# A change to a kernel

A Trainium2 kernel in raw Bass. Each change is traced through the code before it is run; then its result is given, and at the end why.

## The inputs

The reference program's inputs, by name, type and shape:

~~~text
x: float32 [2, 256, 256]
ctx_1024: float32 [2, 4096, 256]
mask_BxS2_bk0: bool [2, 4096]
mask_BxS2_ik0: int32 [2, 4096]
L0_xattn_Wq: float32 [256, 256]
L0_xattn_bq: float32 [256]
L0_xattn_Wk: float32 [256, 256]
L0_xattn_bk: float32 [256]
L0_xattn_Wv: float32 [256, 256]
L0_xattn_bv: float32 [256]
L0_xattn_Wo: float32 [256, 256]
L0_xattn_bo: float32 [256]
L0_attn_scale1: float32 [256]
L0_attn_scale2: float32 [256]
L0_attn_gamma: float32 [256]
L0_attn_qkv_w: float32 [768, 256]
L0_attn_proj_w: float32 [256, 256]
L0_attn_proj_b: float32 [256]
L0_attn_conv1_w: float32 [512, 256]
L0_attn_conv1_b: float32 [512]
L0_attn_conv2_w: float32 [256, 512]
L0_attn_conv2_b: float32 [256]
L0_ffn_w1_w: float32 [1024, 256]
L0_ffn_w1_s: float32 [1024]
L0_ffn_w2_w: float32 [1024, 256]
L0_ffn_w2_s: float32 [1024]
L0_ffn_h1_w: float32 [1024, 1024]
L0_ffn_h1_s: float32 [1024]
L0_ffn_h2_w: float32 [1024, 1024]
L0_ffn_h2_s: float32 [1024]
L0_ffn_w3_w: float32 [256, 1024]
L0_ffn_w3_s: float32 [256]
L1_xattn_Wq: float32 [256, 256]
L1_xattn_bq: float32 [256]
L1_xattn_Wk: float32 [256, 256]
L1_xattn_bk: float32 [256]
L1_xattn_Wv: float32 [256, 256]
L1_xattn_bv: float32 [256]
L1_attn_Wq: float32 [256, 256]
L1_attn_Wk: float32 [256, 256]
L1_attn_Wv: float32 [256, 256]
L1_attn_gamma: float32 [1]
L1_ffn_gate_w: float32 [8, 256]
L1_ffn_w_gate: float32 [8, 128, 256]
L1_ffn_w_up: float32 [8, 128, 256]
L1_ffn_w_down: float32 [8, 256, 128]
L2_xattn_Wq: float32 [256, 256]
L2_xattn_bq: float32 [256]
L2_xattn_Wk: float32 [256, 256]
L2_xattn_bk: float32 [256]
L2_xattn_Wv: float32 [256, 256]
L2_xattn_bv: float32 [256]
L2_attn_W_k: float32 [256, 256]
L2_attn_W_v: float32 [256, 256]
L2_attn_W_o: float32 [256, 256]
L2_ffn_router_w: float32 [256, 8]
L2_ffn_router_b: float32 [8]
L2_ffn_routed_w1: float32 [8, 256, 128]
L2_ffn_routed_w3: float32 [8, 256, 128]
L2_ffn_routed_w2: float32 [8, 128, 256]
L2_ffn_shared_w1: float32 [2, 256, 128]
L2_ffn_shared_w3: float32 [2, 256, 128]
L2_ffn_shared_w2: float32 [2, 128, 256]
L3_xattn_q_w: float32 [256, 256]
L3_xattn_q_b: float32 [256]
L3_xattn_k_w: float32 [256, 256]
L3_xattn_k_b: float32 [256]
L3_xattn_v_w: float32 [256, 256]
L3_xattn_v_b: float32 [256]
L3_attn_Wq: float32 [256, 256]
L3_attn_Wk: float32 [256, 256]
L3_attn_Wv: float32 [512, 256]
L3_attn_Wg: float32 [512, 256]
L3_attn_Wo: float32 [256, 512]
L3_attn_gnorm_w: float32 [128]
L3_ffn_wq: float32 [256, 256]
L3_ffn_bq: float32 [256]
L3_ffn_wk: float32 [256, 256]
L3_ffn_bk: float32 [256]
L3_ffn_wv: float32 [256, 256]
L3_ffn_bv: float32 [256]
L3_ffn_wo: float32 [256, 256]
L3_ffn_bo: float32 [256]
L3_ffn_ln1_g: float32 [256]
L3_ffn_ln1_b: float32 [256]
L3_ffn_ln2_g: float32 [256]
L3_ffn_ln2_b: float32 [256]
L3_ffn_wr: float32 [256, 8]
L3_ffn_w1: float32 [8, 256, 1024]
L3_ffn_b1: float32 [8, 1024]
L3_ffn_w2: float32 [8, 1024, 256]
L3_ffn_b2: float32 [8, 256]
~~~

## The kernel

This version passes the check below. Parts that the changes do not touch are left out, as marked.

~~~python
import itertools
from contextlib import ExitStack
import numpy as np
import concourse.bass as bass
from concourse import mybir
ALU = mybir.AluOpType
ACT = mybir.ActivationFunctionType
F32 = mybir.dt.float32
BF16 = mybir.dt.bfloat16
U8 = mybir.dt.uint8
I32 = mybir.dt.int32
AX = mybir.AxisListType.X
# ... lines 13 to 43 left out
        for name, cols in entries:
# ... lines 45 to 48 left out
WHERE, SPAN, TOTAL = places()
class Silent:
    def then_inc(self, *a):
        return self
# ... lines 53 to 61 left out
    def inc(self, what, *point, by=1):
        what = f"{self.name}_{what}"
        self.count[what] = self.count.get(what, 0) + by
        assert self.at.get(point, (what,))[0] == what, point
        self.latest = self.at[point] = (what, self.count[what])
        return self.semaphore(what), by
# ... lines 68 to 71 left out
    def wait_ge(self, *points):
        need = {}
        for p in points:
            if p is None:
                continue
            what, value = self.at.get(p, (None, 0))
            assert what or type(self.e) is Silent, p
            if value > max(self.seen.get(what, 0), need.get(what, 0)):
                need[what] = value
        for what, value in need.items():
            self.seen[what] = value
            self.e.wait_ge(self.semaphore(what), value)
    def wait_last(self):
        what, value = self.latest
# ... lines 86 to 88 left out
class Banks:
    def __init__(self, has):
        self.has, self.busy, self.rings = has, {}, []
    def ring(self, *slots):
        self.rings.append(Ring(self, slots))
        return self.rings[-1]
# ... lines 95 to 98 left out
    def of(self, *use):
        return self.has.get(use, (0, 1))
class Ring:
    def __init__(self, banks, slots):
        self.banks, self.slots, self.i = banks, slots, 0
    def take(self, use, *gone):
        slot = self.slots[self.i % len(self.slots)]
        self.i += 1
        before = [p for b in slot for p in self.banks.busy.get(b, ())]
        for b in slot:
            self.banks.busy[b] = gone
        assert self.banks.has.setdefault(use, slot) == slot, use
        return slot[0], before
def mm(te, o, pairs, first=True, final=True):
    n = len(pairs)
    for k, (l, r) in enumerate(pairs):
        last = te.matmul(o, l, r, start=first and k == 0, stop=final and k == n - 1, skip_group_check=True)
    return last
def mat(a, kt):
    return a.rearrange("p (k o) -> p k o", k=kt)
def tok(i):
    return slice(i * 128, i * 128 + 128)
def up8(a):
    return a.unsqueeze(2).to_broadcast([128, 4, 8])
def perceiver(nc, pack, x_in, ctx_n, ctx_t, mask0, mask1, rows9, out):
    with ExitStack() as ctx:
        def sb(name, shape, dt=F32):
            return ctx.enter_context(nc.sbuf_tensor(name, shape, dt))
        PS = ctx.enter_context(nc.psum_tensor("PS", [128, 8, 512], F32))
# ... lines 128 to 134 left out
        AR = sb("AR", [128, 15640])
# ... lines 136 to 143 left out
        def view(base, off, *shape):
            n = int(np.prod(shape))
            a = base[:, off:off + n]
            if len(shape) == 2:
                a = a.rearrange("p (a b) -> p a b", b=shape[1])
            if len(shape) == 3:
                a = a.rearrange("p (a b c) -> p a b c", b=shape[1], c=shape[2])
            if len(shape) == 4:
                a = a.rearrange("p (a b c d) -> p a b c d", b=shape[1], c=shape[2], d=shape[3])
            return a
# ... lines 154 to 156 left out
        def sm(*shape):
            n = int(np.prod(shape))
            a = view(SM, sm_at[0], *shape)
            sm_at[0] += n
            assert sm_at[0] < 1150
            return a
        def placed(stage, base, off, first=None, end=None):
# ... lines 164 to 168 left out
            got = {}
# ... lines 170 to 178 left out
        banks = Banks(has)
        PB = banks.ring((0,), (1,), (2,), (3,), (4,), (5,))
        def bank(*use):
            return PS[:, banks.of(*use)[0], :]
# ... lines 183 to 211 left out
        def norm_act(ac, s, rs, name="h"):
# ... lines 213 to 242 left out
        def turn_out(pr, s, name, dst, which):
            for i in range(which, 4, 2):
                pr.wait_ge((name + "_ps", s, i))
                copy = pr.e.copy if which else pr.e.tensor_copy
# ... lines 247 to 293 left out
        def job_half_pe(pe, ring, kind, n, half):
            cols, pairs, first, final = job_halves(kind, n)[half]
# ... lines 296 to 307 left out
        def job_act(ac, kind, n):
            ps = bank("job", kind, n)
# ... lines 310 to 366 left out
        def begin_act(ac, s, rs, name="h"):
# ... lines 368 to 405 left out
        def xattn(s, W, scale, places, masked):
            sm_begin()
            rs_n, st, mv = sm(4), sm(4, 6), sm(4, 2)
            Wq, Wk, Wv = (mat(W[k], 2) for k in ("Wq", "Wk", "Wv"))
            S = [view(AR, places[k], KEYS) for k in range(2)]
            PT = [view(AR, places[2] + 512 * k, 512) for k in range(4)]
            QT = view(AR, places[2], 2, 512)
            OT, CX = HT, Hf.rearrange("p (k t) -> p k t", k=2)
# ... lines 414 to 418 left out
            def pe_part(pe):
# ... lines 420 to 460 left out
                src, Wf, ready = OT, Wv, [("ot", s, i) for i in range(4)]
                if project:
# ... lines 463 to 467 left out
                    src, Wf, ready = CX, mat(W["Wo"], 2), [("cx", s, m) for m in range(2)]
# ... lines 469 to 508 left out
                        ve.tensor_reduce(mxc[:, i, c:c + 1], o, AX, ALU.max).then_inc(*dv.inc("score", "mxc", s, i, c))
# ... lines 510 to 683 left out
        def dve_1(dv):
# ... lines 685 to 698 left out
            for b2, m in bm:
                ps = bank("km", 1, b2, m)
# ... lines 701 to 708 left out
            for b2, m in bm:
                ps, t = bank("at", 1, b2, m), tmp1[:, b2, m * 256:m * 256 + 256]
# ... lines 711 to 722 left out
                ve.tensor_tensor(y, y, HB1[:, i, :], ALU.add).then_inc(*dv.inc("proj", "yh", 1, i))
# ... lines 724 to 783 left out
        for name, cols in PACK["s2"]:
# ... lines 785 to 835 left out
        def act_2(ac):
# ... lines 837 to 846 left out
            for l in range(2):
                for m in range(8):
                    ac.wait_ge(("l_ps", 2, l, m), *[(f"h{l}", 2, k) for k in range(8)])
                    ae.activation(dst[:, m, :], bank("l", 2, l, m), ACT.Gelu,
                                  scale=W2["h1s" if l == 0 else "h2s"][:, m:m + 1]).then_inc(
# ... lines 852 to 894 left out
        def pe_4(pe):
# ... lines 896 to 910 left out
            for i in range(4):
                b, before = PB.take(("s", 4, i), ("p", 4, i))
                pe.wait_ge(*before, *[(n, 4, m) for n, m in fg4])
                mm(te, PS[:, b, 0:256], [(GT4[:, m, tok(i)], FT4[:, m, (i // 2) * 256:(i // 2) * 256 + 256])
                                         for m in range(2)]).then_inc(*pe.inc("score", "s_ps", 4, i))
# ... lines 916 to 922 left out
        def evict_4(pr, which):
            copy = pr.e.copy if which else pr.e.tensor_copy
            for n, m in fg4[which::2]:
                pr.wait_ge((n + "_ps", 4, m))
                copy((FT4 if n == "f" else GT4)[:, m, :], bank(n, 4, m)).then_inc(*pr.inc("proj", n, 4, m))
            for i in range(which, 4, 2):
                pr.wait_ge(("v_ps", 4, i))
                copy(HV4[:, i, :], bank("v", 4, i)[:, 0:256]).then_inc(*pr.inc("proj", "v", 4, i))
        def turned_4(pr, which):
            copy = pr.e.copy if which else pr.e.tensor_copy
            for i in range(which, 4, 2):
                pr.wait_ge(("pt_ps", 4, i))
                copy(PT4[:, i, :], bank("pt", 4, i)[:, 0:256]).then_inc(*pr.inc("turn", "pt", 4, i))
# ... lines 936 to 959 left out
        def act_4(ac):
# ... lines 961 to 965 left out
            for i in range(4):
                ac.wait_ge(("nb", 4, i))
                ac.e.activation(P4[:, i, :], bank("s", 4, i)[:, 0:256], ACT.Exp, bias=nb4[:, i:i + 1],
                                accum_out=sum4[:, i:i + 1]).then_inc(*ac.inc("exp", "p", 4, i))
# ... lines 970 to 1001 left out
        def logits_dve(dv, s, lg, row=None):
# ... lines 1003 to 1009 left out
        def rows8_pe(pe, s, R):
            b, before = PB.take(("rt", s), ("rt", s))
            pe.wait_ge(*before, ("R", s))
# ... lines 1013 to 1015 left out
        def rows8_dve(dv, s, dst):
            dv.wait_ge(("rt_ps", s))
            dv.e.tensor_copy(dst, PS[0:8, banks.of("rt", s)[0], :]).then_inc(*dv.inc("route", "rt", s))
        ACC = [PS[:, 6 + i // 2, (i % 2) * 256:(i % 2) * 256 + 256] for i in range(4)]
        def experts(s, W, n, n_gated, R, RT, work, gate_first):
# ... lines 1021 to 1025 left out
            ready = lambda e: ("h", s, "gated" if gate_first else "row" if e < n_gated else "up", e)
            def pe_part(pe):
# ... lines 1028 to 1038 left out
                def down(e):
                    pe.wait_ge(ready(e))
                    h = HB[e % 3]
                    for i in range(4):
                        z = te.matmul(ACC[i], h[:, tok(i)], W[f"d{e}"], start=e == 0 and i % 2 == 0, stop=e == n - 1,
                                      skip_group_check=True)
# ... lines 1045 to 1047 left out
                rows8_pe(pe, s, R)
                for e in range(n):
                    if e < n_gated:
                        b, before = PB.take(("rb", s, e), ("rb", s, e))
                        pe.wait_ge(*before, ("rt", s))
                        te.matmul(PS[:, b, :], W["esel"][0:8, e * 128:e * 128 + 128], RT, start=True, stop=True,
                                  skip_group_check=True).then_inc(*pe.inc("expert", "rb_ps", s, e))
# ... lines 1055 to 1084 left out
            def act_part(ac):
                ae = ac.e
                for e in range(n):
                    g, rb = GB[e % 2], RB[e % 2]
                    if e < n_gated:
                        ac.wait_ge(("rb_ps", s, e), row_gone(e - 2) if e > 1 else None)
                        ae.copy(rb, bank("rb", s, e)).then_inc(*ac.inc("expert", "rb", s, e))
# ... lines 1092 to 1099 left out
        s5_rs = sm(4)
        lg5, top5, eq5, m5, oh5 = sm(4, 8), sm(4), sm(4, 8), sm(4), sm(4, 8)
        rw5, R5 = sm(4), sm(4, 8)
# ... lines 1103 to 1112 left out
        def dve_5(dv):
# ... lines 1114 to 1119 left out
            dv.e.tensor_tensor(R5, oh5, up8(rw5), ALU.mult).then_inc(*dv.inc("route", "R", 5))
# ... lines 1121 to 1140 left out
        W7, w7_load = placed("s7", AR, 1810)
# ... lines 1142 to 1148 left out
        def split_r_dve(dv, key, x, r, bias, scale, *points):
            dv.wait_ge(*points)
            dv.e.tensor_scalar(r, x, bias, scale, ALU.add, ALU.mult).then_inc(*dv.inc("split", "r", *key))
        def split_p0_act(ac, key, p, r, *points):
            ac.wait_ge(("r", *key), *points)
            ac.e.copy(p, r).then_inc(*ac.inc("split", "p0", *key))
# ... lines 1155 to 1157 left out
        def split_p1_act(ac, key, p, r):
            ac.wait_ge(("rest", *key))
            ac.e.copy(p, r).then_inc(*ac.inc("split", "p1", *key))
        def split_p2_pool(pl, key, p, r, p1):
            pl.wait_ge(("p1", *key))
            pl.wait_last()
            pl.e.tensor_tensor(p, r, p1, ALU.subtract).then_inc(*pl.inc("split", "p2", *key))
        def split_done(*key):
            return [("p0", *key), ("p1", *key), ("p2", *key)]
        def of_unit(u):
            return u // 4, u % 4, slice((u // 4) * 256, (u // 4) * 256 + 256)
        def head_rows(j):
# ... lines 1170 to 1199 stand in the diff
                            for j in range(4):
                                h = 4 * g + j
                                z = te.matmul(PS[head_rows(j), 6 + u % 2, 0:256], VP[:, 2 * b2 + kt, 17 * h:17 * h + 32],
                                              PT[u % R][:, j, kt * 256:kt * 256 + 256], start=kt == 0, stop=kt == 1,
                                              skip_group_check=True)
# ... lines 1205 to 1242 stand in the diff
                *pl.inc("fill", "vp", s))
            pl.wait_last()
            pl.e.memset(VP[:, :, 272:288], 1.0).then_inc(*pl.inc("fill", "vp", s))
        def values_pe(pe, s, W_):
            for n in range(4):
                b, before = PB.take(("v", s, n), ("v", s, n))
                pe.wait_ge(*before)
# ... lines 1250 to 1255 left out
        def values_dve(dv, s, VP, row=None):
            for n in range(4):
                dv.wait_ge(("v_ps", s, n), ("vp", s))
                p = by_head(bank("v", s, n)[:, 0:256])
                if row is None:
                    dv.e.tensor_copy(by_head(VP[:, n, :]), p).then_inc(*dv.inc("proj", "v", s, n))
                else:
                    dv.e.tensor_tensor(by_head(VP[:, n, :]), p, by_head(row), ALU.add).then_inc(
                        *dv.inc("proj", "v", s, n))
        sm_begin()
# ... lines 1266 to 1279 stand in the diff
            turn_all(pe, 7, "ht", H, "h")
            jobs_pe(pe, "t7")
            for g in range(4):
                b, before = PB.take(("q", 7, g), ("kp", 7, g))
                pe.wait_ge(*before, *ht_all(7), ("w", 7))
                mm(te, PS[:, b, :], [(Wkp7[:, kt, tok(g)], HT[:, kt, :]) for kt in range(2)], True, False).then_inc(
                    *pe.inc("proj", "q_ps", 7, g))
            for g in range(4):
                pe.wait_ge(("sq", 7, g))
                te.matmul(PS[:, banks.of("q", 7, g)[0], :], W7["nsel"], SQ7[:, g, :], start=False, stop=True,
                          skip_group_check=True).then_inc(*pe.inc("proj", "n_ps", 7, g))
# ... lines 1291 to 1305 stand in the diff
            ve = dv.e
            after(dv, 7)
            norm_dve(dv, 7, X, H, xmv, s7_rs, *x_norm(7))
            turn_out(dv, 7, "ht", HT, 0)
            for g in range(4):
                dv.wait_ge(("n_ps", 7, g))
                ve.tensor_scalar(QP7[:, g, :], bank("q", 7, g), W7["rows"][:, 0:1], W7["rows"][:, 1:2], ALU.mult,
                                 ALU.add).then_inc(*dv.inc("proj", "qp", 7, g))
            for g in range(4):
                dv.wait_ge(("bd_ps", 7, g))
                ve.tensor_tensor(BD7[:, g, :], bank("bd", 7, g)[:, 0:128], W7["bd32"], ALU.mult).then_inc(
                    *dv.inc("proj", "bd", 7, g))
            values_dve(dv, 7, VP7)
# ... lines 1319 to 1322 left out
        def act_7(ac):
            begin_act(ac, 7, s7_rs)
            warm(ac, ACT.Exp)
# ... lines 1326 to 1330 left out
            for g in range(4):
                ac.wait_ge(("qp", 7, g))
                ac.e.activation(KP7[:, g, :], bank("q", 7, g), ACT.Identity, scale=W7["rows"][:, 2:3],
                                bias=W7["rows"][:, 3:4]).then_inc(*ac.inc("proj", "kp", 7, g))
# ... lines 1335 to 1337 left out
        def pool_7(pl):
            after(pl, 7)
            ones_pool(pl, 7, VP7)
# ... lines 1341 to 1352 left out
        s8_rs = sm(4)
        lg8 = sm(4, 8)
        top8, eq8, m8, oh8 = sm(4), sm(4, 8), sm(4), sm(4, 8)
        l8, ex8, R8, den8 = sm(4, 8), sm(4, 8), sm(4, 8), sm(4)
        top8b, eq8b, m8b, oh8b = sm(4), sm(4, 8), sm(4), sm(4, 8)
# ... lines 1358 to 1366 left out
        def dve_8(dv):
# ... lines 1368 to 1386 left out
            ve.reciprocal(den8, den8).then_inc(*dv.inc("route", "rden", 8))
            dv.wait_ge(("rden", 8))
            ve.tensor_tensor(R8, R8, up8(den8), ALU.mult).then_inc(*dv.inc("route", "R", 8))
            dve_experts_8(dv)
            dv.end(8)
        def act_8(ac):
            begin_act(ac, 8, s8_rs)
            warm(ac, ACT.Exp)
# ... lines 1395 to 1397 left out
            ac.e.activation(ex8, ex8, ACT.Exp).then_inc(*ac.inc("route", "ex", 8))
# ... lines 1399 to 1417 left out
        s9_rs = sm(4)
        MX9, mxs9, ri9 = sm(2, 2, 2, 4), sm(2, 2, 2), sm(2, 2, 2)
        t9 = sm(2, 2, 16)
# ... lines 1421 to 1423 left out
        M_ROWS = [slice(64 * e, 64 * e + 49) for e in range(2)]
        R_ROWS = [slice(64 * e, 64 * e + 50) for e in range(2)]
# ... lines 1426 to 1435 left out
        AHEAD = 10
# ... lines 1437 to 1492 left out
        def pe_9(pe):
# ... lines 1494 to 1499 left out
            def best(g, e, b, y):
                b2, pr, _ = of_pair(g // 8)
                c = 2 * (g % 4) + y
                return te.matmul(PS[:, b + y, :], QQ9[M_ROWS[e], pr, 0, tok(2 * b2 + g % 8 // 4)],
                                 KM9[g // 8 % 4][M_ROWS[e], c * 512:c * 512 + 512], start=True, stop=True,
                                 skip_group_check=True)
            def score_bank(p, s, e):
                ring = SR9 if 8 * p + s // 2 + AHEAD < 128 else LR9
# ... lines 1508 to 1510 left out
            def score(p, s, e, b, z, rest):
                _, pr, cols = of_pair(p)
# ... lines 1513 to 1516 left out
            def best_beside(g, e, p, s):
# ... lines 1518 to 1522 left out
                z.then_inc(*pe.inc("best", "best_ps", 9, g, e))
                last.then_inc(*pe.inc("score", "st_ps", 9, p, s, 1 - e))
            def both(p, s):
# ... lines 1526 to 1531 left out
                a.then_inc(*pe.inc("score", "st_ps", 9, p, s, 0))
                b.then_inc(*pe.inc("score", "st_ps", 9, p, s, 1))
            def turn_rows(p):
# ... lines 1535 to 1538 left out
                te.transpose(pb[:, 128:256], MM9[:, p % 2, 1, :], IDB9).then_inc(*pe.inc("turned", "row_ps", 9, p))
            def select(n):
                m, kind = n // 2, n % 2
                got = [PB4.take(("sel", kind, 4 * m + k), ("qr" if kind else "qm", 4 * m + k)) for k in range(4)]
                pe.wait_ge(*[p for _, before in got for p in before], ("p0", 9, "q", m), ("p1", 9, "q", m),
# ... lines 1544 to 1569 left out
            for what, n, k in pair_steps():
# ... lines 1571 to 1585 left out
                if what == "mix":
                    p, s = n // 16, n % 16
                    b2, pr, _ = of_pair(p)
# ... lines 1589 to 1595 left out
        def dve_9(dv):
# ... lines 1597 to 1601 left out
            def best(g, e):
# ... lines 1603 to 1608 left out
            def best_rows(p):
                a = p % 2
                to = MM9[:, a].rearrange("p i (e c) -> p e i c", e=2)
                dv.wait_ge(("best", 9, 8 * p + 7, 0), ("best", 9, 8 * p + 7, 1))
                ve.tensor_reduce(mxs9[:, a], MX9[:, a], AX, ALU.max).then_inc(*dv.inc("best", "mxs", 9, p))
                dv.wait_ge(("mxs", 9, p), ("mm", 9), ("row_ps", 9, p - 2) if p > 1 else None)
                ve.tensor_copy(to[:, :, :, 32], mxs9[:, a]).then_inc(*dv.inc("best", "mm_hi", 9, p))
# ... lines 1616 to 1618 left out
            def turn_rows(p):
                _, pr, cols = of_pair(p)
# ... lines 1621 to 1629 left out
            for what, n, k in itertools.chain(start_steps(), pair_steps()):
# ... lines 1631 to 1638 left out
                if what == "finish":
                    b2, pr, _ = of_pair(n)
                    ps = bank("fin", n)[:, 0:68].rearrange("p (i e r) -> p i e r", i=2, e=2)
# ... lines 1642 to 1654 left out
        def act_9(ac):
# ... lines 1656 to 1663 left out
            def exp(p, s, e):
# ... lines 1665 to 1671 left out
            for what, n, k in start_steps():
                if what == "job":
                    job_act(ac, n, k)
                if what == "select":
                    m, kind = n // 2, n % 2
                    for pr in range(4 * m, 4 * m + 4):
                        ps = bank("sel", kind, pr)[0:114, :]
                        ac.wait_ge(("sel_ps", n))
                        if kind:
                            ae.copy(QQ9[0:114, pr, 1, :], ps).then_inc(*ac.inc("proj", "qr", pr))
                        else:
                            ae.activation(QQ9[0:114, pr, 0, :], ps, ACT.Identity, bias=W9["ones2"][0:114, :]).then_inc(
# ... lines 1684 to 1686 left out
            for what, n, k in pair_steps():
# ... lines 1688 to 1694 left out
                if what == "mix" and n % 16 == 15:
                    p = n // 16
                    ac.wait_ge(("mix", 9, p, 15), ("fin_ps", 9, p - 2) if p > 1 else None)
                    ae.copy(CX9[p % 2], PS[:, 7, 0:256]).then_inc(*ac.inc("mixed", "cx", 9, p))
# ... lines 1699 to 1714 left out
        def fetch_m(sp, p, *points):
            b2, pr, _ = of_pair(p)
            to, name = KM9[p % 4], f"km{p % 4}"
            for e in range(2):
                for row, part in ((0, 0), (16, 0), (33, 1)):
                    row += 64 * e
                    sp.wait_ge(*keys_stored(p), *points)
                    sp.e.dma_start(to[row:row + 16], kd9[part, b2, 32 * pr + 16 * e:32 * pr + 16 * e + 16, :]).then_inc(
                        *sp.lands(name, "km", p))
                if pr < 4:
                    sp.wait_ge(("mask_out",))
                    sp.e.dma_start(to[64 * e + 32:64 * e + 33], md9[b2:b2 + 1, :]).then_inc(*sp.lands(name, "km", p))
        def fetch_r(sp, p, *points):
            b2, pr, _ = of_pair(p)
            to, name = KR_9[p % 3], f"kr{p % 3}"
            for e in range(2):
                for row, part in ((0, 0), (16, 1), (34, 2)):
                    row += 64 * e
                    sp.wait_ge(*keys_stored(p), *points)
                    sp.e.dma_start(to[row:row + 16], kd9[part, b2, 32 * pr + 16 * e:32 * pr + 16 * e + 16, :]).then_inc(
                        *sp.lands(name, "kr", p))
                if p < 3:
                    sp.e.dma_start(to[64 * e + 32:64 * e + 34].bitcast(F32), rows9).then_inc(
                        *sp.lands(name, "kr", p))
        def sync_9(sp):
# ... lines 1740 to 1746 left out
            for what, n, k in pair_steps():
# ... lines 1748 to 1756 left out
                if what == "mix" and n // 16 == 7 and n % 4 == 3:
                    q = n % 16 // 4
                    sp.wait_ge(("mix", 9, 7, 4 * q + 3), *[("stored", "v", j) for j in range(16, 32)])
# ... lines 1760 to 1779 left out
        def pe_10(pe):
# ... lines 1781 to 1799 left out
            for b2, h in bh:
                r = slice(64 * (h % 2), 64 * (h % 2) + 64)
                b, before = PB.take(("at", 10, b2, h), ("at", 10, b2, h))
                pe.wait_ge(*before, *[("rot", n) for n in range(4)])
                for j in range(2):
                    z = te.matmul(PS[:, b, j * 256:j * 256 + 256], RK[r, h // 2, tok(2 * b2 + j)],
                                  RQ[r, h // 2, b2 * 256:b2 * 256 + 256], start=True, stop=True, skip_group_check=True)
                z.then_inc(*pe.inc("score", "at_ps", 10, b2, h))
# ... lines 1808 to 1828 left out
        def dve_10(dv):
# ... lines 1830 to 1842 left out
            for b2, h in bh:
                dv.wait_ge(("at_ps", 10, b2, h))
                ve.tensor_tensor(AT10[:, 4 * b2 + h, :].rearrange("p (j t) -> p j t", j=2),
                                 bank("at", 10, b2, h).rearrange("p (j t) -> p j t", j=2), dec10[:, :, h, :],
                                 ALU.mult).then_inc(*dv.inc("score", "at", 10, b2, h))
# ... lines 1848 to 1878 left out
        def turned_out_10(pr, which):
            copy = pr.e.copy if which else pr.e.tensor_copy
            for i in range(which, 4, 2):
                pr.wait_ge(("ot_ps", 10, i))
                copy(OT10[:, :, tok(i)], bank("ot", 10, i).rearrange("p (h t) -> p h t", h=4)).then_inc(
                    *pr.inc("turn", "ot", 10, i))
        def act_10(ac):
# ... lines 1886 to 1890 left out
            for i in range(4):
                ac.wait_ge(("v_ps", 10, i))
                ae.copy(VV[:, i, :], bank("v", 10, i)).then_inc(*ac.inc("proj", "v", 10, i))
# ... lines 1894 to 1921 left out
            sp.wait_ge(*points)
            sp.e.dma_start(ER[e % 4], pack[:, s0:s0 + 4096]).then_inc(*sp.lands(f"expert{e % 4}", "ew", e))
        def sync_10(sp):
            after(sp, 10)
            sp.e.dma_start(*w11_load).then_inc(*sp.lands("w11", "w", 11))
            for e in range(3):
                load_expert(sp, e)
# ... lines 1929 to 1935 stand in the diff
        dn11, GG11 = sm(4), sm(4, 8)
        X1, X2 = view(CNf, 0, 4, 256), view(CNf, 1024, 4, 256)
        QP11, KP11, CTX11 = (view(CNf, 2048 * k, 4, 512) for k in range(1, 4))
        PT11 = [view(CNf, 8192 + 2048 * k, 4, 512) for k in range(3)]
        RC11 = view(CNf, 14336, 2, 256)
        MM11 = view(CNf, 14848, 2, 2, 128)
        o = SPAN["s11"][1]
# ... lines 1943 to 1948 left out
        pe_attend_11, dve_attend_11, act_attend_11 = attention(
            11, QP11, KP11, VP11, CTX11, PT11, RC11, W11["dsel"], 1.0, lambda u: [("mq", 11, u)], free=("mq", 11, 7))
        B11 = banks.ring((0, 1, 2, 3), (4, 5, 6, 7))
# ... lines 1952 to 1974 left out
        def pe_11(pe):
# ... lines 1976 to 1978 left out
            for g in range(4):
                for w, name in ((Wq11, "qp"), (Wk11, "kp")):
# ... lines 1981 to 1985 left out
            for u in range(9):
                if u < 8:
                    b2, g, cols = of_unit(u)
                    b, before = B11.take(("best", 11, u), ("mq", 11, u))
                    pe.wait_ge(*before, ("qp", 11, g), ("kp", 11, g))
                    for i in range(2):
                        for j in range(4):
                            r = head_rows(j)
                            z = te.matmul(PS[:, b + j, i * 256:i * 256 + 256], QP11[r, g, tok(2 * b2 + i)],
# ... lines 1995 to 2001 stand in the diff
            pe_attend_11(pe)
            for i in range(4):
                b, before = PB.take(("y", 11, i), ("x2", i))
                pe.wait_ge(*before, *[("ctx", 11, 4 * (i // 2) + g) for g in range(4)])
                mm(te, PS[:, b, 0:256], [(CTX11[:, g, tok(i)], Wo11[:, g, :]) for g in range(4)]).then_inc(
                    *pe.inc("proj", "y_ps", 11, i))
# ... lines 2008 to 2016 left out
            te.matmul(blocks, TRIU11, M12, start=True, stop=False, skip_group_check=True)
            for n in range(7):
                first = n + 1 if n < 3 else 4 if n == 3 else n + 1
                row = M12[:, n:n + 1, :].to_broadcast([128, 8 - first, 8])
                z = te.matmul(blocks[:, first:8, :], ONES11, row, start=False, stop=n == 6, skip_group_check=True)
            z.then_inc(*pe.inc("proj", "lo_ps", 11))
            for what, e in expert_steps():
                p = e % 2
                if what == "rows":
                    rows8_pe(pe, 11, GG11)
                    pe.wait_ge(("rt", 11), ("x2", 3))
                    for i in range(4):
                        te.matmul(ACC[i], GT11[:, tok(i)], W11["b2"][0:8, :], start=i % 2 == 0, stop=False,
                                  skip_group_check=True).then_inc(*pe.inc("expert", "acc_b", i))
# ... lines 2031 to 2056 left out
                if what == "combine":
                    pe.wait_ge(("gdt", e), ("yy", e))
                    for i in range(4):
                        z = te.matmul(ACC[i], GDT11[p][:, tok(i)], YY11[p], start=False, stop=e == 7, skip_group_check=True)
                    z.then_inc(*pe.inc("expert", "combined", e))
            pe.end(11)
        def dve_11(dv):
# ... lines 2064 to 2091 left out
            for g in range(4):
                dv.wait_ge(("qp_ps", 11, g))
                ve.tensor_scalar(QP11[:, g, :], bank("qp", 11, g), W11["bq"][:, g:g + 1], 0.25, ALU.add,
                                 ALU.mult).then_inc(*dv.inc("proj", "qp", 11, g))
            values_dve(dv, 11, VP11, W11["bv"])
            def add_row(u):
                b2, g, cols = of_unit(u)
                dv.wait_ge(("row_ps", 11, u))
                ve.tensor_tensor(QP11[:, g, cols], QP11[:, g, cols], bank("best", 11, u)[:, 0:256], ALU.add).then_inc(
# ... lines 2101 to 2116 stand in the diff
                dv.wait_ge(("y_ps", 11, i), ("x1b", i))
                ve.tensor_tensor(X2[:, i, :], bank("y", 11, i)[:, 0:256], X1[:, i, :], ALU.add).then_inc(
                    *dv.inc("x", "x2", i))
            for i in range(4):
                stats_dve(dv, 11, X2, st11b, mv11b, i, "x2", ("x2", i))
            norm_dve(dv, "11b", X2, H, mv11b, s11_rs[2], ("x2_mv", 11, 3), name="h11")
            for i in (0, 2):
# ... lines 2124 to 2127 left out
            logits_dve(dv, 11, lg11)
# ... lines 2129 to 2139 left out
            ve.tensor_reduce(mxl11, lg11, AX, ALU.max).then_inc(*dv.inc("route", "oh_top", 11))
            first_of("oh", lg11, mxl11, eq11, m11, oh11)
            dv.wait_ge(("oh", 11))
            ve.scalar_tensor_tensor(out=l11, in0=oh11, scalar=-3e38, in1=lg11, op0=ALU.mult, op1=ALU.add).then_inc(
# ... lines 2144 to 2147 left out
            ve.tensor_tensor(pr11, lg11, up8(mxl11), ALU.subtract).then_inc(*dv.inc("route", "under", 11))
# ... lines 2149 to 2151 left out
            ve.reciprocal(den11, den11).then_inc(*dv.inc("route", "rden", 11))
            dv.wait_ge(("rden", 11))
# ... lines 2154 to 2166 left out
            for what, e in expert_steps():
# ... lines 2168 to 2173 left out
                if what == "weights":
# ... lines 2175 to 2186 left out
                    ve.tensor_tensor(GG11, k1_11, up8(dn11), ALU.mult).then_inc(*dv.inc("route", "R", 11))
                if what == "rows":
                    rows8_dve(dv, 11, GT11)
                if what == "gates":
                    for i in range(4):
                        dv.wait_ge(("R", 11), ("gdt_ps", e - 2) if e > 1 else ("y_ps", 11, 3))
# ... lines 2193 to 2210 left out
        def act_11(ac):
# ... lines 2212 to 2216 left out
            warm(ac, ACT.Exp)
            for g in range(4):
                ac.wait_ge(("kp_ps", 11, g))
                ae.activation(KP11[:, g, :], bank("kp", 11, g), ACT.Identity, bias=W11["bk"][:, g:g + 1]).then_inc(
                    *ac.inc("proj", "kp", 11, g))
# ... lines 2222 to 2224 left out
            warm(ac, ACT.Exp)
            for i in (1, 3):
                for kt in range(2):
                    ac.wait_ge(("ht_ps", "11b", i))
                    ae.activation(HT[:, kt, tok(i)], bank("ht", "11b", i)[:, tok(kt)], ACT.Identity,
                                  scale=W11["g2"][:, kt:kt + 1], bias=W11["b2n"][:, kt:kt + 1]).then_inc(
                        *ac.inc("turn", "ht", "11b", i))
            ac.wait_ge(("under", 11))
            ae.activation(pr11, pr11, ACT.Exp).then_inc(*ac.inc("route", "ex", 11))
            for what, e in expert_steps():
                p = e % 2
                if what == "dispatch":
                    for kt in range(2):
                        ac.wait_ge(("bt_ps", e), ("hh_ps", e - 2, 1) if e > 1 else ("y_ps", 11, 3))
                        ae.activation(BT11[p][:, kt, :], bank("bt", e)[:, tok(kt)], ACT.Identity,
                                      scale=W11["g2"][:, kt:kt + 1], bias=W11["b2n"][:, kt:kt + 1]).then_inc(
# ... lines 2241 to 2247 left out
                if what == "result":
                    ac.wait_ge(("yy_ps", e), ("combined", e - 2) if e > 1 else None)
                    ae.copy(YY11[p], bank("yy", e)[:, 0:256]).then_inc(*ac.inc("expert", "yy", e))
            end_act(ac, 11)
        def pool_11(pl):
# ... lines 2253 to 2256 left out
            ge.memset(MM11, 0.0).then_inc(*pl.inc("fill", "mm", 11))
# ... lines 2258 to 2347 left out
        banks.again()
        block = ctx.enter_context(nc.Block())
        @block.sync
        def _(eng):
            sync_program(Program("sp", eng, semaphore, at))
        @block.tensor
        def _(eng):
            tensor_program(Program("pe", eng, semaphore, at))
        @block.vector
        def _(eng):
            vector_program(Program("dve", eng, semaphore, at))
        @block.scalar
        def _(eng):
            scalar_program(Program("act", eng, semaphore, at))
        @block.gpsimd
        def _(eng):
# ... lines 2364 to 2383 left out
def _constants():
# ... lines 2385 to 2395 left out
    c["dsel"] = ds
# ... lines 2397 to 2425 left out
def _pack(a):
    R = _rows_to_partitions
# ... lines 2428 to 2432 left out
    L = "L0_xattn_"
    put("s0", Wq=R(a[L + "Wq"]), Wk=R(a[L + "Wk"].T), Wv=R(a[L + "Wv"]), Wo=R(a[L + "Wo"]), bq=_col(a[L + "bq"]),
        bk=_col(a[L + "bk"]), bv=_col(a[L + "bv"]), bo=_row(a[L + "bo"]))
    L = "L0_attn_"
    put("s1", qkv=R(a[L + "qkv_w"].T), proj=R(a[L + "proj_w"].T), conv1=R(a[L + "conv1_w"].T),
        conv2=R(a[L + "conv2_w"].T), s1=_col(a[L + "scale1"]), s2=_col(a[L + "scale2"]), gamma=_row(a[L + "gamma"]),
        pb=_row(a[L + "proj_b"]), c1b=_col(a[L + "conv1_b"]), c2b=_row(a[L + "conv2_b"]))
    L = "L0_ffn_"
    put("s2", w1=R(a[L + "w1_w"].T), w2=R(a[L + "w2_w"].T), w3=R(a[L + "w3_w"].T), w1s=_col(a[L + "w1_s"]),
        w2s=_col(a[L + "w2_s"]), h1s=_col(a[L + "h1_s"]), h2s=_col(a[L + "h2_s"]), w3s=_row(a[L + "w3_s"]))
    for l, n in enumerate(("h1_w", "h2_w")):
        w = a[L + n].T
        for m in range(8):
            g["s2h", f"h{8 * l + m}"] = R(w[:, m * 128:m * 128 + 128])
    for st, L in (("s3", "L1_xattn_"), ("s6", "L2_xattn_")):
        put(st, Wq=R(a[L + "Wq"].T), Wk=R(a[L + "Wk"]), Wv=R(a[L + "Wv"].T), bq=_col(a[L + "bq"]),
            bk=_col(a[L + "bk"]), bv=_row(a[L + "bv"]))
    L = "L1_attn_"
    put("s4", Wq=R(a[L + "Wq"].T), Wk=R(a[L + "Wk"].T), Wv=R(a[L + "Wv"].T),
        gamma=np.broadcast_to(a[L + "gamma"].reshape(1, 1), (128, 1)))
    L = "L1_ffn_"
    put("s5", gate=R(a[L + "gate_w"].T))
    for e in range(8):
        put("s5", **{f"g{e}": R(a[L + "w_gate"][e].T), f"u{e}": R(a[L + "w_up"][e].T), f"d{e}": a[L + "w_down"][e].T})
    L = "L2_attn_"
    put("s7", Wkp=R(_pad_out(a[L + "W_k"].T)), Wk=R(a[L + "W_k"].T), Wvp=R(_pad_out(a[L + "W_v"].T)),
        Wo=_pad_in(a[L + "W_o"].T))
    L = "L2_ffn_"
    put("s8", rw=R(a[L + "router_w"]), rb=_row(a[L + "router_b"], 4))
    for e in range(10):
        k, n = ("routed", e) if e < 8 else ("shared", e - 8)
        put("s8", **{f"g{e}": R(a[f"{L}{k}_w1"][n]), f"u{e}": R(a[f"{L}{k}_w3"][n]), f"d{e}": a[f"{L}{k}_w2"][n]})
    L = "L3_xattn_"
    put("s9", Wq=R(a[L + "q_w"].T), Wk=R(a[L + "k_w"].T), Wv=R(a[L + "v_w"].T), bq=_col(a[L + "q_b"]),
        bk=_col(a[L + "k_b"]), bv=_row(a[L + "v_b"]))
    L = "L3_attn_"
    def swap(w):
        return np.ascontiguousarray(w.reshape(4, 2, 32, 256)[:, ::-1]).reshape(256, 256)
    put("s10", Wq=R(a[L + "Wq"].T), Wqs=R(swap(a[L + "Wq"]).T), Wk=R(a[L + "Wk"].T), Wks=R(swap(a[L + "Wk"]).T),
# ... lines 2472 to 2478 stand in the diff
        bq=_col(_pad_out(a[L + "bq"].reshape(1, 256))), bk=_col(bk), bv=_row(a[L + "bv"]), bo=_row(a[L + "bo"]),
        g1=_col(a[L + "ln1_g"]), b1n=_col(a[L + "ln1_b"]), g2=_col(a[L + "ln2_g"]), b2n=_col(a[L + "ln2_b"]),
        wr=R(a[L + "wr"]), b1=_col(a[L + "b1"].reshape(-1)), b2=b2)
    for e in range(8):
        put("s11e", **{f"w1_{e}": R(a[L + "w1"][e]), f"w2_{e}": R(a[L + "w2"][e])})
    out = np.empty((128, TOTAL), np.float32)
    for stage, entries in PACK.items():
        for name, cols in entries:
            o, _ = WHERE[stage, name]
            v = g[stage, name] if (stage, name) in g else c[name]
            s = SPAN[stage][0] + o
            assert v.shape == (128, cols), (stage, name, v.shape, cols)
            out[:, s:s + cols] = v
# ... lines 2492 to 2517 left out
~~~

## The check

Each version is built for the chip and then run in the instruction-level simulator with its race detector on. The run must end, and the outputs must be finite and agree with the reference within bounds. A version can fail by a data race, a semaphore race, a deadlock, NaN or inf, wrong values, a read of memory that it has not written, or a refusal by the build. The simulator fills memory that was never written with NaN and refuses most reads of bytes that still belong to an earlier tile. The race detector takes semaphore waits and drains, with what follows from them, as order. Queue order serves between TensorE's matmuls and transposes, except in the row-tile case below; on another engine it does not order a compute instruction's write after an earlier compute instruction's read, whatever the distance. It also counts as data races, when nothing orders them, two engines on one PSUM bank and 32-partition quadrant, reads included; two matmuls from different row tiles of one tiling mode into one bank and quadrant; and two Pool instructions in which different Q7 cores both read or both write the same 16 partitions, the cores being counted from each operand's start partition. A wait on an engine's compute instruction covers its earlier compute instructions. Most reads of SBUF or PSUM bytes last written under another tensor's name are refused, padding included.

## Change 1, to the kernel above

~~~diff
--- before.py
+++ after.py
@@ -1170,30 +1170,37 @@
             return slice(32 * j, 32 * j + 32)
         def attention_steps():
             for u in range(8):
-                yield "score", u
+                yield "score", u, 0
+                yield "score", u, 1
+                if u == 0:
+                    yield "extra", 0, 0
                 if u:
-                    yield "mix", u - 1
+                    yield "mix", u - 1, 0
                 if u > 1:
-                    yield "fold", u - 2
-            yield "mix", 7
-            yield "fold", 6
-            yield "fold", 7
-        def attention(s, QP, KP, VP, CTX, PT, RC, dsel, scale, ready, AO=None, BD=None, free=None):
+                    yield "fold", u - 2, 0
+            yield "mix", 7, 0
+            yield "fold", 6, 0
+            yield "fold", 7, 0
+        def attention(s, QP, KP, VP, CTX, PT, RC, dsel, scale, ready, extra=(None, None), free=None):
             P1, ST = banks.ring((0,), (1,)), banks.ring((2, 3, 4, 5))
             R = len(PT)
             def pe_part(pe):
                 te = pe.e
-                for what, u in attention_steps():
+                for what, u, kt in attention_steps():
                     b2, g, cols = of_unit(u)
                     if what == "score":
-                        b, before = ST.take(("st", s, u), ("e", s, u, 1))
-                        pe.wait_ge(*before, *ready(u))
-                        for kt in range(2):
-                            for j in range(4):
-                                r = head_rows(j)
-                                z = te.matmul(PS[:, b + j, kt * 256:kt * 256 + 256], KP[r, g, tok(2 * b2 + kt)],
-                                              QP[r, g, cols], start=True, stop=True, skip_group_check=True)
-                        z.then_inc(*pe.inc("attend", "st_ps", s, u))
+                        if kt == 0:
+                            b, before = ST.take(("st", s, u), ("e", s, u, 1))
+                            if u == 0:
+                                pe.wait_ge(*before)
+                        pe.wait_ge(("e", s, u - 1, kt) if u else None, *ready(u))
+                        for j in range(4):
+                            r = head_rows(j)
+                            z = te.matmul(PS[:, b + j, kt * 256:kt * 256 + 256], KP[r, g, tok(2 * b2 + kt)],
+                                          QP[r, g, cols], start=True, stop=True, skip_group_check=True)
+                        z.then_inc(*pe.inc("attend", "st_ps", s, u, kt))
+                    if what == "extra" and extra[0]:
+                        extra[0](pe, P1)
                     if what == "mix":
                         pe.wait_ge(("e", s, u, 1), *[("v", s, n) for n in range(4)], ("c", s, u - 2) if u > 1 else free)
                         for kt in range(2):
@@ -1205,38 +1212,34 @@
                         z.then_inc(*pe.inc("attend", "mix", s, u))
                     if what == "fold":
                         b, before = P1.take(("fold", s, u), ("ctx", s, u))
-                        pe.wait_ge(*before, ("c", s, u), ("bd", s, 3) if BD is not None else None)
-                        if BD is not None:
-                            te.matmul(PS[:, b, 0:256], BD[:, g, :], CTX[:, g, cols], start=True, stop=True,
-                                      skip_group_check=True)
+                        pe.wait_ge(*before, ("c", s, u))
                         te.matmul(PS[:, b, 256:512], dsel, CTX[:, g, cols], start=True, stop=True,
                                   skip_group_check=True).then_inc(*pe.inc("attend", "fold_ps", s, u))
             def dve_part(dv):
                 ve = dv.e
-                for what, u in attention_steps():
+                for what, u, _ in attention_steps():
                     b2, g, cols = of_unit(u)
-                    if what == "mix":
-                        dv.wait_ge(("mix", s, u))
-                        ve.tensor_copy(CTX[:, g, cols], PS[:, 6 + u % 2, 0:256]).then_inc(*dv.inc("attend", "c", s, u))
+                    if what == "extra" and extra[1]:
+                        extra[1](dv)
                     if what == "fold":
                         ps, r = bank("fold", s, u), RC[:, u % 2, :]
                         dv.wait_ge(("fold_ps", s, u))
                         ve.reciprocal(r, ps[:, 256:512]).then_inc(*dv.inc("attend", "rden", s, u))
                         dv.wait_ge(("rden", s, u))
-                        if BD is not None:
-                            ve.scalar_tensor_tensor(out=AO[:, g, cols], in0=ps[:, 0:256], scalar=0.25, in1=r,
-                                                    op0=ALU.mult, op1=ALU.mult).then_inc(*dv.inc("attend", "ctx", s, u))
-                        else:
-                            ve.tensor_tensor(CTX[:, g, cols], CTX[:, g, cols], r, ALU.mult).then_inc(
-                                *dv.inc("attend", "ctx", s, u))
+                        ve.tensor_tensor(CTX[:, g, cols], CTX[:, g, cols], r, ALU.mult).then_inc(
+                            *dv.inc("attend", "ctx", s, u))
             def act_part(ac):
-                for what, u in attention_steps():
+                for what, u, kt in attention_steps():
+                    b2, g, cols = of_unit(u)
                     if what == "score":
                         b = banks.of("st", s, u)[0]
-                        for y in range(2):
-                            ac.wait_ge(("st_ps", s, u), ("mix", s, u - R) if u >= R else None)
-                            ac.e.activation(PT[u % R][:, 2 * y:2 * y + 2, :], PS[:, b + 2 * y:b + 2 * y + 2, :], ACT.Exp,
-                                            scale=scale).then_inc(*ac.inc("exp", "e", s, u, y))
+                        half = slice(kt * 256, kt * 256 + 256)
+                        ac.wait_ge(("st_ps", s, u, kt), ("mix", s, u - R) if u >= R else None)
+                        ac.e.activation(PT[u % R][:, :, half], PS[:, b:b + 4, half], ACT.Exp, scale=scale).then_inc(
+                            *ac.inc("exp", "e", s, u, kt))
+                    if what == "mix":
+                        ac.wait_ge(("mix", s, u))
+                        ac.e.copy(CTX[:, g, cols], PS[:, 6 + u % 2, 0:256]).then_inc(*ac.inc("attend", "c", s, u))
             return pe_part, dve_part, act_part
         def ones_pool(pl, s, VP):
             pl.e.memset(VP[:, :, 0:272].rearrange("p n (h r) -> p n h r", r=17)[:, :, :, 16], 1.0).then_inc(
@@ -1266,14 +1269,27 @@
         s7_rs = sm(4)
         QP7, KP7, CTX7 = (view(CNf, 2048 * k, 4, 512) for k in range(3))
         o = 1810 + SPAN["s7"][1]
-        AO7, RC7 = view(AR, o, 4, 512), view(AR, o + 2048, 2, 256)
+        BW7, RC7 = view(AR, o, 4, 256), view(AR, o + 2048, 2, 256)
         PT7 = [view(CNf, 6144, 4, 512), view(AR, o + 2560, 4, 512)]
         SQ7 = PT7[1]
         VP7, BD7 = view(AR, 0, 4, 288), view(AR, 1152, 4, 128)
         Wkp7, Wk7, Wvp7, Wo7 = mat(W7["Wkp"], 2), mat(W7["Wk"], 2), mat(W7["Wvp"], 2), mat(W7["Wo"], 4)
+        def merged_pe(pe, ring):
+            for y in range(2):
+                b, before = ring.take(("bw", 7, y), ("bw", 7, y))
+                pe.wait_ge(*before, *[("bd", 7, g) for g in range(4)])
+                for k in range(2):
+                    z = pe.e.matmul(PS[:, b, k * 256:k * 256 + 256], BD7[:, 2 * y + k, :], Wo7[:, 2 * y + k, :], start=True,
+                                    stop=True, skip_group_check=True)
+                z.then_inc(*pe.inc("proj", "bw_ps", 7, y))
+        def merged_dve(dv):
+            for y in range(2):
+                dv.wait_ge(("bw_ps", 7, y))
+                dv.e.tensor_scalar(BW7[:, 2 * y:2 * y + 2, :].rearrange("p a b -> p (a b)"), bank("bw", 7, y), 0.25, None,
+                                   ALU.mult).then_inc(*dv.inc("proj", "bw", 7, y))
         pe_attend_7, dve_attend_7, act_attend_7 = attention(
-            7, QP7, KP7, VP7, CTX7, PT7, RC7, W7["dsel"], 0.5, lambda u: [("qp", 7, u % 4), ("kp", 7, u % 4)], AO=AO7,
-            BD=BD7)
+            7, QP7, KP7, VP7, CTX7, PT7, RC7, W7["dsel"], 0.5, lambda u: [("qp", 7, u % 4), ("kp", 7, u % 4)],
+            extra=(merged_pe, merged_dve))
         def pe_7(pe):
             te = pe.e
             begin_pe(pe, 7)
@@ -1291,15 +1307,15 @@
             for g in range(4):
                 b, before = PB.take(("bd", 7, g), ("bd", 7, g))
                 pe.wait_ge(*before)
-                mm(te, PS[:, b, 0:128], [(Wkp7[:, kt, tok(g)], Wvp7[:, kt, tok(g)]) for kt in range(2)]).then_inc(
+                mm(te, PS[:, b, 0:128], [(Wvp7[:, kt, tok(g)], Wkp7[:, kt, tok(g)]) for kt in range(2)]).then_inc(
                     *pe.inc("proj", "bd_ps", 7, g))
             values_pe(pe, 7, Wk7)
             jobs_pe(pe, "s7")
             pe_attend_7(pe)
             for i in range(4):
                 b, before = PB.take(("y", 7, i), ("x", 7, i))
-                pe.wait_ge(*before, *[("ctx", 7, 4 * (i // 2) + g) for g in range(4)])
-                mm(te, PS[:, b, 0:256], [(AO7[:, g, tok(i)], Wo7[:, g, :]) for g in range(4)]).then_inc(
+                pe.wait_ge(*before, *[("ctx", 7, 4 * (i // 2) + g) for g in range(4)], ("bw", 7, 0), ("bw", 7, 1))
+                mm(te, PS[:, b, 0:256], [(CTX7[:, g, tok(i)], BW7[:, g, :]) for g in range(4)]).then_inc(
                     *pe.inc("proj", "y_ps", 7, i))
             pe.end(7)
         def dve_7(dv):
@@ -1929,7 +1945,7 @@
         sm_begin()
         s11_rs = [sm(4) for _ in range(3)]
         st11, mv11, st11b, mv11b = sm(4, 6), sm(4, 2), sm(4, 6), sm(4, 2)
-        mxs11, lg11 = sm(2, 4, 2), sm(4, 8)
+        lg11 = sm(4, 8)
         pr11, mxl11, den11, l11 = sm(4, 8), sm(4), sm(4), sm(4, 8)
         eq11, m11, top11b, eq11b, m11b = sm(4, 8), sm(4), sm(4), sm(4, 8), sm(4)
         k1_11, k2_11, LO11, l2_11 = sm(4, 8), sm(4, 8), sm(4, 8), sm(4, 8)
@@ -1995,7 +2011,7 @@
                                           KP11[r, g, cols], start=True, stop=True, skip_group_check=True)
                     z.then_inc(*pe.inc("best", "best_ps", 11, u))
                 if u:
-                    pe.wait_ge(("neg", 11, u - 1))
+                    pe.wait_ge(("best", 11, u - 1, 0), ("best", 11, u - 1, 1))
                     for i in range(2):
                         z = te.transpose(PS[:, banks.of("best", 11, u - 1)[0], tok(i)], MM11[:, (u - 1) % 2, i, :], ident)
                     z.then_inc(*pe.inc("best", "row_ps", 11, u - 1))
@@ -2101,16 +2117,14 @@
                     *dv.inc("best", "mq", 11, u))
             for u in range(8):
                 b = banks.of("best", 11, u)[0]
+                to = MM11[:, u % 2].rearrange("p i (j r) -> p j i r", r=32)[:, :, :, 16]
                 for y in range(2):
-                    dv.wait_ge(("best_ps", 11, u), ("neg", 11, u - 2) if u > 1 else None)
-                    ve.tensor_reduce(mxs11[:, u % 2, 2 * y:2 * y + 2, :],
+                    dv.wait_ge(("best_ps", 11, u), ("row_ps", 11, u - 2) if u > 1 else ("mm", 11))
+                    ve.tensor_reduce(to[:, 2 * y:2 * y + 2, :],
                                      PS[:, b + 2 * y:b + 2 * y + 2, :].rearrange("p j (i k) -> p j i k", i=2), AX,
                                      ALU.max).then_inc(*dv.inc("best", "best", 11, u, y))
                     if u and y == 0:
                         add_row(u - 1)
-                dv.wait_ge(("best", 11, u, 0), ("best", 11, u, 1), ("row_ps", 11, u - 2) if u > 1 else ("mm", 11))
-                ve.tensor_scalar(MM11[:, u % 2].rearrange("p i (j r) -> p j i r", r=32)[:, :, :, 16], mxs11[:, u % 2], -1.0,
-                                 None, ALU.mult).then_inc(*dv.inc("best", "neg", 11, u))
             add_row(7)
             dve_attend_11(dv)
             for i in range(4):
@@ -2472,7 +2486,7 @@
         Wv=R(a[L + "Wv"].T), Wg=R(a[L + "Wg"].T), Wo=R(a[L + "Wo"].T), gn=_row(a[L + "gnorm_w"]))
     L = "L3_ffn_"
     bk = _pad_out(a[L + "bk"].reshape(1, 256)).reshape(16, 32)
-    bk[:, 16] = 1.0
+    bk[:, 16] = -1.0
     b2 = np.zeros((128, 256), np.float32)
     b2[:8] = a[L + "b2"]
     put("s11", Wq=R(_pad_out(a[L + "wq"])), Wk=R(_pad_out(a[L + "wk"])), Wv=R(a[L + "wv"]), Wo=_pad_in(a[L + "wo"]),
~~~

### Trace

**Step 1. The hunks, in order.**
- `attention_steps`: "score" splits into kt 0 and 1, and a step "extra" is added at u=0.
- `pe_part` score: each kt issues 4 matmuls into banks 2..5 (ring `ST`), columns kt*256..+256, with point `("st_ps", s, u, kt)`. The wait on `before` becomes `("e", s, u-1, kt)` for u>0.
- Fold: the BD matmul and its `("bd", s, 3)` wait are removed.
- `dve_part`: the CTX eviction leaves DVE, the AO branch goes, and the `extra[1]` call is added.
- `act_part`: Exp reads `PS[:, b:b+4, half]` per kt. The CTX copy from bank 6+u%2 moves here.
- Stage 7: BW7 (4×256) replaces AO7 at AR offset o. `merged_pe` uses ring P1 (banks 0, 1), and `merged_dve` writes BW7.
- `pe_7`: the bd operands are swapped, and the y projection reads CTX7 and BW7.
- Stage 11: `mxs11` is dropped, the transpose waits on the "best" points, and the reduce writes MM11 column 16 directly.
- `_pack`: `bk[:, 16]` becomes -1.0.

**Step 2. Score banks, unit 0.** `ST = banks.ring((2, 3, 4, 5))` has one slot, so b=2 for every u.

PE order at u=0:
- Score kt=0 waits on `before` and `ready(0)`, writes `PS[head_rows.., 2+j, 0:256]` on all 128 partitions (the output is `PS[:, b + j, ...]`), then increments `("st_ps", s, 0, 0)`.
- Score kt=1 runs `pe.wait_ge(("e", s, u - 1, kt) if u else None, *ready(u))`. At u=0 this is `None` plus `ready(0)`, which is already in `seen`, so no wait is emitted. It writes `PS[:, 2..5, 256:512]`.

ACT order at u=0:
- `ac.wait_ge(("st_ps", s, 0, 0), None)`, then the activation reads `PS[:, 2:6, 0:256]`.

Does anything order that Exp against PE's kt=1 matmuls? ACT waits only for kt=0, and PE waits for no "e" point before kt=1. The two touch banks 2..5 on all four quadrants, at disjoint columns. The Trainium skill, "PSUM — Partial Sum Buffer", states that two engines on one bank and quadrant collide even at disjoint columns. The check counts that as a data race. So the TensorE write to columns 256:512 and the ScalarE read of columns 0:256 are unordered in the same banks, first in stage 7 at u=0.

A correction to the first bullet: `head_rows(j)` slices the operands KP and QP only, and the output covers partitions 0..127.

**Step 3. Score banks, later units.**
- u=1, kt=0: PE waits on `("e", s, 0, 0)` only and writes columns 0:256 of banks 2..5. ACT's Exp `("e", s, 0, 1)` reads columns 256:512 of the same banks and comes after the awaited instruction, so the wait does not cover it.
- u=1, kt=1 waits on `("e", s, 0, 1)`, while Exp (1,0) is free to run beside it.
- u=4: before score (4,0), PE issued mix 2, which waited on `("e", s, 2, 1)`. Score (4,0) waits on `("e", s, 3, 0)`. Exp (3,1) is again uncovered.
- u=7: score (7,0) is unordered with Exp (6,1), and score (7,1) with Exp (7,0).

The old code took `before = ("e", s, u-1, 1)`, which covered both Exps, and incremented `st_ps` after all eight matmuls. The change removes both orderings, and the conflict recurs in every unit of stages 7 and 11.

**Step 4. Row tiles.** The matmul j uses rows 32j..32j+32 and bank 2+j. For kt=0 and kt=1 the same j lands in the same bank, so each bank sees one row tile. No PE-to-PE conflict arises here.

**Step 5. Deadlock?**
- ACT order: e(0,0), e(0,1), e(1,0), e(1,1), c(0), e(2,0), e(2,1), c(1), and so on.
- PE order: s(0,0), s(0,1), extra, s(1,0), s(1,1), mix 0, s(2,0), s(2,1), mix 1, fold 0.
- e(2,0) with R=2 waits on `("mix", 7, 0)`, which PE issues earlier. Mix 0 needs e(0,1), already done.
- Mix 2 needs c(0), and fold 0 needs c(0). ACT issues c(0) after mix 0, before e(2,0).
- Tail: mix 7 needs e(7,1) and c(5), and fold 7 needs c(7), which follows mix 7.
- Extra: `merged_pe` waits on `("bd", 7, g)`, incremented by DVE before `dve_attend_7`. Fold 0 takes bank 0 with `before = ("bw", 7, 0)` and fold 1 takes bank 1 with `("bw", 7, 1)`. DVE produces both first, from `bw_ps`.

Every wait points backward along these orders, so there is no cycle.

**Step 6. The CTX copy on ACT.** ACT reads bank 6+u%2 after `("mix", s, u)`. PE's next write to that bank, mix u+2, waits on `("c", s, u)`. DVE's in-place multiply of `CTX[:, g, cols]` follows `fold_ps`, which follows `("c", s, u)`, so both PE's read and ACT's write come first. ScalarE may read PSUM and write fp32 to SBUF. The `rden` write into `RC[:, u % 2]` waits on fold u, whose `before` is `("ctx", s, u-2)`, and that covers the earlier read.

**Step 7. BW7 and the algebra.** `merged_pe` writes two single matmuls per bank with `start=True`. The second clears written-bits only, and nothing accumulates afterwards. The old path was 0.25·(BDᵀ·CTX)·r, then contracted with Wo, which is (CTX·r)ᵀ·BD·Wo·0.25. The new BW is lhsTᵀ·Wo, so lhsT must be the old BD transposed, which the operand swap gives, provided `bd32` is symmetric. It also needs r to be equal across each 32-row block. The lines that build `bd32` and `dsel` are left out. BW7 takes 1024 of the old 2048 columns, and DVE writes it before the y matmuls, which wait on `("bw", 7, 0)` and `("bw", 7, 1)`.

**Step 8. Stage 11 maxima.** The reduce output `to[:, 2y:2y+2, :]` has shape [128, 2, 2], matching the reduce of [128, 2, 2, 256]. It waits on `("mm", 11)` for u<2, and otherwise on `("row_ps", 11, u-2)`, the transpose that last read that MM11 slot. The transpose into bank b of unit u-1 waits on both "best" points, so DVE has finished reading it. The sign moves into `bk[:, 16] = -1.0`: +max times -1 equals the old -max times +1. This place closes.

**Step 9. Weighing.** Steps 4 to 8 find no fault in the printed lines. Steps 2 and 3 find a TensorE write and a ScalarE read on banks 2..5, same quadrants, with no semaphore between them on any schedule. It is met first at stage 7, u=0: score kt=1 against `("e", 7, 0, 0)`. The version is forecast to fail as a data race by PSUM bank conflict.

Verdict before the run: it fails with a data race (chance of passing: 3 in 100).

### Result

The version failed with a data race.

~~~text
PsumBankConflict: PSUM bank conflict (core 0): Activation READ(PS) and the earlier PE WRITE(PS) both use PSUM bank 2, partitions 0-31, and nothing orders them: the earlier instruction is PE instruction #1653 and engine Activation is only synchronized with PE instructions through #1652.
Prior Instruction I-2817 :  PE Matmult out=[dt.float32@PS_set+1280:[[4096, 128], [1, 256]]] in=[dt.float32@CN_set:[[16384, 32], [1, 256]], dt.float32@CN_set+2176:[[16384, 32], [1, 128]]] start_tensor_calc=True stop_tensor_calc=True tile_size=(32, 128) tile_position=(0, 0) 
Current Instruction I-12145 : ACT Activation wait:S[pe_attend]>=1 out=[dt.float32@CN_set+6144:[[16384, 128], [512, 4], [1, 256]]] in=[dt.float32@PS_set+1024:[[4096, 128], [512, 4], [1, 256]], 0, 0.5, 0] func=ActivationFunctionType.Exp  update:S[act_exp]++1
~~~

## Trying a fix

Steps 2 and 3 found this: Activation's Exp on PSUM bank 2, columns 0:256, holds `pe_attend` >= 1 (#1652), while PE #1653 (I-2817, PS+1280) opens the kt=1 half. A repair must give each half its own banks; splitting by head pair does so within banks 2 to 5.

~~~diff
--- before.py
+++ after.py
@@ -1195,8 +1195,9 @@
                                 pe.wait_ge(*before)
                         pe.wait_ge(("e", s, u - 1, kt) if u else None, *ready(u))
-                        for j in range(4):
-                            r = head_rows(j)
-                            z = te.matmul(PS[:, b + j, kt * 256:kt * 256 + 256], KP[r, g, tok(2 * b2 + kt)],
-                                          QP[r, g, cols], start=True, stop=True, skip_group_check=True)
+                        for k in range(2):
+                            for j in range(2 * kt, 2 * kt + 2):
+                                r = head_rows(j)
+                                z = te.matmul(PS[:, b + j, k * 256:k * 256 + 256], KP[r, g, tok(2 * b2 + k)],
+                                              QP[r, g, cols], start=True, stop=True, skip_group_check=True)
                         z.then_inc(*pe.inc("attend", "st_ps", s, u, kt))
                     if what == "extra" and extra[0]:
@@ -1234,8 +1235,7 @@
                     if what == "score":
                         b = banks.of("st", s, u)[0]
-                        half = slice(kt * 256, kt * 256 + 256)
                         ac.wait_ge(("st_ps", s, u, kt), ("mix", s, u - R) if u >= R else None)
-                        ac.e.activation(PT[u % R][:, :, half], PS[:, b:b + 4, half], ACT.Exp, scale=scale).then_inc(
-                            *ac.inc("exp", "e", s, u, kt))
+                        ac.e.activation(PT[u % R][:, 2 * kt:2 * kt + 2, :], PS[:, b + 2 * kt:b + 2 * kt + 2, :], ACT.Exp,
+                                        scale=scale).then_inc(*ac.inc("exp", "e", s, u, kt))
                     if what == "mix":
                         ac.wait_ge(("mix", s, u))
~~~

Half 0 now owns banks 2 and 3, half 1 banks 4 and 5. Each Exp waits for its own four matmuls, and the next unit's half waits for that Exp, so every meeting in stages 7 and 11 is ordered. Each bank still serves one row tile, and counts and order of points stay. The remaining risk is a second fault hidden behind the first, in the merged weights, the `CTX` copy on ACT or left-out lines; the printed code shows none. Chance of passing: 88 in 100.

The patched version passed the check.

The patch cures the fault: each half has its own two banks, and a half's next matmuls wait for its Exp. The run confirms this in the check; the patched version was not run on a chip. "A repair must give each half its own banks" is too strong: semaphore waits that order the two halves would also serve. The patch gives up only the split by key half for one by head pair; the two-step overlap stays.

## Why change 1 failed

The rule comes from the check and from the Trainium skill, "PSUM — Partial Sum Buffer": accesses by two engines to one bank and quadrant must be ordered, even at disjoint columns. Before the change, one `st_ps` after all eight matmuls held back both Exps, and the next unit waited for the second Exp.

By that page a chip would be harmed where the two overlap: status 1004 and mostly wrong reads (not run).

The trace in hindsight. The forecast was right, and step 2 decided it by the real cause.

Step 3's conflicts in later units follow from the code, but the run stopped before them (not run). Step 5 rested on left-out lines for the place of `dve_attend_7`, and step 7 on left-out lines for `bd32` and `dsel`. The patched version keeps the BW7 path, the CTX copy on ScalarE and the stage 11 sign change, so its pass settles those doubts for the check, though no run tested these hunks alone.

To carry over. When a change splits a matmul group and its PSUM reader into column halves of the same banks, list the banks and quadrants that each engine may touch at once. Any two accesses by different engines to one bank and quadrant, two reads included, must be ordered, whatever the columns.
